# A change to a kernel

A Trainium2 kernel in Tile. Each change is traced through the code before it is run; then its result is given, and at the end why.

## The inputs

From the reference program:

~~~python
kernel_name = 'mk_cond_resid_d1_seqx_r2_c37050'
_drawn_inputs = setup_inputs
def setup_inputs(seed: int=0):
    np.random.seed(seed)
    _w = jnp.asarray
    def _rec_inputs():
        import jax
        import jax.numpy as jnp
        _rk = jax.random.key(seed)
        x = 7.22e-05 + 1 * jax.random.normal(jax.random.fold_in(_rk, 1), (8, 512, 1024), jnp.float32)
        _lenS = 512 - jax.random.randint(jax.random.fold_in(_rk, 7), (8,), 0, max(1, 512 // 4) + 1, jnp.int32)
        _lenS2 = 512 - jax.random.randint(jax.random.fold_in(_rk, 8), (8,), 0, max(1, 512 // 4) + 1, jnp.int32)
        cond_2048 = jax.random.bernoulli(jax.random.fold_in(_rk, 11), 0.5063, (8, 1024)).astype(jnp.float32)
        return (x, cond_2048)
    x, cond_2048 = _rec_inputs()
    def _L0_cond_setup():
        import jax, jax.numpy as jnp
        import numpy as np
        NH = 8
        NEG = -1e+30
        key = jax.random.key(seed)
        k1, k2, k3, k4 = jax.random.split(key, 4)
        B, D, T = (4, 512, 1024)
        x = jax.random.normal(k1, (B, D, T), dtype=jnp.float32)
        mask = jax.random.randint(k2, (B, T), 0, 2).astype(jnp.float32)
        lim = float(np.sqrt(6.0 / (D + D)))
        Wq = jax.random.uniform(k3, (D, D), dtype=jnp.float32, minval=-lim, maxval=lim)
        Wo = jax.random.uniform(k4, (D, D), dtype=jnp.float32, minval=-lim, maxval=lim)
        return {'x': x, 'mask': mask, 'Wq': Wq, 'Wo': Wo}
    _L0_cond_all = _L0_cond_setup()
    _L0_cond_in = {k: v for k, v in _L0_cond_all.items() if k in ('Wq', 'Wo')}
    del _L0_cond_all
    return {'x': x, 'cond_2048': cond_2048, 'L0_cond_Wq': _L0_cond_in['Wq'], 'L0_cond_Wo': _L0_cond_in['Wo']}
def setup_inputs(seed=0):
    import zlib
    import numpy as np
    out = dict(_drawn_inputs(seed))
    spreads = {}
    factors = {}
    for name, (base, spread) in spreads.items():
        noise = np.random.default_rng([zlib.crc32(name.encode()), seed]).standard_normal(out[name].shape)
        drawn = base * np.exp(spread * noise) if base else spread * noise
        out[name] = jnp.asarray(drawn.astype(out[name].dtype))
    for name, factor in factors.items():
        out[name] = (out[name] * factor).astype(out[name].dtype)
    return out
~~~

## The kernel

This version passes the check below. Parts that the changes do not touch are left out, as marked.

~~~python
import math
from collections import deque
from contextlib import ExitStack
import concourse.bass as bass
import concourse.tile as tile
from concourse import mybir
from concourse.masks import make_identity
from concourse._compat import with_exitstack
F32 = mybir.dt.float32
I32 = mybir.dt.int32
AF = mybir.ActivationFunctionType
ALU = mybir.AluOpType
AX = mybir.AxisListType
PSUM = bass.MemoryType.PSUM
DRAM = bass.MemoryType.DRAM
NH = 8
NEG = -1e30
BIG = 3.0e38
Q = 32
SHORT = 544
LONG = 576
TINY = 1e-26
@with_exitstack
def attention_of_all_tokens(ctx, tc, x, mask, out, ident, wqT, woT):
    nc = tc.nc
    B, D, T = x.shape
    P = 128
    DK = D // NH
    SCALE = 1.0 / math.sqrt(DK)
    ND = D // P
    NT = T // P
    NB = 512
    NN = T // NB
    G = NB // P
    A = P // Q
    sb = ctx.enter_context(tc.tile_pool(name="gsb", bufs=2))
    ps = ctx.enter_context(tc.tile_pool(name="gps", bufs=2, space=PSUM))
    dr = ctx.enter_context(tc.tile_pool(name="gdr", bufs=2, space=DRAM))
    def bank(name):
        return ps.tile([P, NB], F32, tag="t", name=name, bufs=4)
    xs, cqs, ncs, npens = {}, {}, {}, {}
    def load_batch(b):
        xs[b] = []
        for c in range(ND):
            xt = sb.tile([P, T], F32, tag="x", name=f"x_{b}_{c}", bufs=ND)
            nc.sync.dma_start(xt, x[b, c * P : (c + 1) * P, :])
            xs[b].append(xt)
    def load_mask(b):
        cq = sb.tile([P, NT], F32, tag="cq", name=f"cq_{b}")
        with nc.allow_non_contiguous_dma(reason="a column of the mask"):
            nc.sync.dma_start(cq, mask[b].rearrange("(t p) -> p t", p=P))
        n = sb.tile([P, NB], F32, tag="nc", name=f"nc_{b}")
# ... lines 53 to 58 left out
        npen = sb.tile([P, T], F32, tag="npen", name=f"npen_{b}")
# ... lines 60 to 63 left out
    def prep_tasks(b, pr):
        nm = f"{b}_{pr}"
        qT = sb.tile([P, T], F32, tag="qT", name=f"qT_{nm}", bufs=1)
        def project(n):
            cols = slice(n * NB, (n + 1) * NB)
            pq = bank(f"pq_{nm}_{n}")
            for dc in range(ND):
                nc.tensor.matmul(
                    pq,
                    wqT[:, dc, pr * P : (pr + 1) * P],
                    xs[b][dc][:, cols],
                    start=(dc == 0),
                    stop=(dc == ND - 1),
                )
            nc.scalar.copy(qT[:, cols], pq)
            if n < NN - 1:
                return
            for h in range(2):
                rows = slice(h * DK, (h + 1) * DK)
                q2 = sb.tile([P, T], F32, tag="q2", name=f"q2_{nm}_{h}", bufs=3)
                nc.sync.dma_start(q2[0:DK, :], qT[rows, :])
                nc.sync.dma_start(q2[DK:P, 0:NB], qT[rows, NB:T])
                nc.sync.dma_start(q2[DK:P, NB:T], qT[rows, 0:NB])
                k2 = sb.tile([P, NB], F32, tag="k2", name=f"k2_{nm}_{h}", bufs=3)
                nc.gpsimd.tensor_tensor(k2, q2[:, 0:NB], ncs[b], ALU.mult)
                q2s[b, pr, h], k2s[b, pr, h] = q2, k2
        def values():
            v = sb.tile([P, T], F32, tag="v", name=f"v_{nm}", bufs=1)
            nc.vector.transpose(
                v.rearrange("p (j b) -> p b j", j=Q), qT.rearrange("p (b j) -> p b j", j=Q)
            )
            vds[b, pr] = dr.tile([P, T], F32, tag="vd", name=f"vd_{nm}", bufs=3)
            nc.sync.dma_start(vds[b, pr], v)
        return [lambda n=n: project(n) for n in range(NN)] + [values]
    vds = {}
    def spread(b, pr, h):
        if (b, pr) not in vds:
            return
        v4 = sb.tile([P, DK, T // Q], F32, tag="v4", name=f"v4_{b}_{pr}_{h}", bufs=2)
        for a in range(A):
            nc.sync.dma_start(
                v4[a * Q : (a + 1) * Q, :, :].rearrange("i (d j) b -> i d (j b)", d=2),
                vds[b, pr][h * DK : (h + 1) * DK, :].rearrange("(d i) n -> i d n", i=Q),
            )
        v4s[b, pr, h] = v4
    es, rs, sums, ris, tes, rbs, cTs, avs = {}, {}, {}, {}, {}, {}, {}, {}
    def scores(u):
        b, pr, h, c = u
        nm = "%d_%d_%d_%d" % u
        q2, k2 = q2s[b, pr, h], k2s[b, pr, h]
        s = ps.tile([P, T], F32, tag="s", name=f"s_{nm}")
# ... lines 115 to 123 left out
        if c == 0:
            sums[b, pr, h] = sb.tile([P, NT], F32, tag="sum", name=f"sum_{nm}")
            rs[b, pr, h] = sb.tile([P, T // Q, NT, Q], F32, tag="r", name=f"r_{nm}")
        e = sb.tile([P, T], F32, tag="e", name=f"e_{nm}", bufs=3)
        least = sb.tile([P, 1], F32, tag="least", name=f"least_{nm}", bufs=4)
# ... lines 129 to 134 left out
        es[u] = e
    def turn(u):
        b, pr, h, c = u
        nc.vector.transpose(
            rs[b, pr, h][:, :, c, :], es.pop(u).rearrange("p (b j) -> p b j", j=Q)
        )
    def invert(head):
        ris[head] = sb.tile([P, NT], F32, tag="ri", name="ri_%d_%d_%d" % head)
        nc.vector.reciprocal(ris[head], sums.pop(head))
    def shares(head):
        b, pr, h = head
# ... lines 146 to 149 left out
        rt = sb.tile([NT, P], F32, tag="rt", name=f"rt_{nm}")
        nc.scalar.copy(rt, pt[:NT, :P])
        row = dr.tile([NT, P], F32, tag="row", name=f"row_{nm}")
        nc.sync.dma_start(row, rt)
        if h == 0:
            rbs[b, pr] = sb.tile([P, T], F32, tag="rb", name=f"rb_{nm}", bufs=1)
# ... lines 156 to 159 left out
    def attend(head, part):
        b, pr, h = head
# ... lines 162 to 180 left out
        if h == 0:
            tes[b, pr] = [
                sb.tile([P, NT, A, Q], F32, tag=f"te{m}", name=f"te{m}_{nm}", bufs=1)
                for m in range(2)
            ]
            cTs[b, pr] = [
                sb.tile([P, NB], F32, tag="cT", name=f"cT_{nm}_{n}", bufs=10) for n in range(NN)
# ... lines 188 to 207 left out
    def output(b, ec, n):
        nm = f"{b}_{ec}_{n}"
        cols = slice(n * NB, (n + 1) * NB)
        xr = sb.tile([P, NB], F32, tag="xr", name=f"xr_{nm}")
        nc.sync.dma_start(xr, x[b, ec * P : (ec + 1) * P, cols])
        po = bank(f"po_{nm}")
        for dc in range(ND):
            nc.tensor.matmul(
                po,
                woT[:, dc, ec * P : (ec + 1) * P],
                cTs[b, dc][n],
                start=(dc == 0),
                stop=(dc == ND - 1),
            )
        o = sb.tile([P, NB], F32, tag="o", name=f"o_{nm}")
        nc.scalar.copy(o, po)
        nc.gpsimd.tensor_tensor(o, o, xr, ALU.add)
        nc.scalar.dma_start(out[b, ec * P : (ec + 1) * P, cols], o)
# ... lines 226 to 270 left out
def attention_of_kept_tokens(ctx, tc, x, mask, wq, wo, out, ident, wqT, woT, verdict, flag):
    nc = tc.nc
    B, D, T = x.shape
    P = 128
    DK = D // NH
    SCALE = 1.0 / math.sqrt(DK)
    ND = D // P
    NT = T // P
    NB = 512
    NN = T // NB
    G = NB // P
    A = P // Q
    NQ = 4
    NC = -(-LONG // P)
    LAST = NC - 1
    LP = LAST * P
    W = NC * P
    assert LP < SHORT < LONG == LP + DK and DK == P // 2
    NK = KH = END = 0
    sizes, places = [], []
    def fit_to(n):
        nonlocal NK, KH, END
        NK, KH, END = n, n // 2, n - LP
        assert DK % END == 0
        sizes[:] = [P] * LAST + [END]
        places[:] = [slice(END + c * P, END + (c + 1) * P) for c in range(LAST)] + [slice(0, END)]
    sb = ctx.enter_context(tc.tile_pool(name="fsb", bufs=2))
    ps = ctx.enter_context(tc.tile_pool(name="fps", bufs=2, space=PSUM))
    dr = ctx.enter_context(tc.tile_pool(name="fdr", bufs=2, space=DRAM))
    keep = ctx.enter_context(tc.tile_pool(name="keep", bufs=1))
    count = keep.tile([P, LONG], F32, name="count")
    zero = keep.tile([1, D], F32, name="zero")
    quadrant = keep.tile([P, A], F32, name="quadrant")
    within = keep.tile([P, Q], F32, name="within")
    key = keep.tile([P, NC], F32, name="key")
    kept = keep.tile([P, B], F32, name="kept")
    origin = keep.tile([P, B, NT], I32, name="origin")
    placed = keep.tile([P, B, NT], F32, name="placed")
    block_origin = keep.tile([P, B, NT], I32, name="block_origin")
    pads = keep.tile([P, B, NC], F32, name="pads")
    pens = keep.tile([P, B, NC], F32, name="pens")
    low = keep.tile([P, 2, LAST], F32, name="low")
    lowest = keep.tile([P, DK], F32, name="lowest")
    sums = [keep.tile([P, 2, LAST], F32, name=f"sums_{i}") for i in range(2)]
    ends = [keep.tile([P, 2], F32, name=f"ends_{i}") for i in range(2)]
    rings = [keep.tile([P, W], F32, name=f"qT_{i}") for i in range(4)]
    lacks = keep.tile([P, B], F32, name="lacks")
    ris = [keep.tile([P, Q], F32, name=f"ris_{i}") for i in range(2)]
    homes = [keep.tile([B * NT, P], F32, name=f"home_{i}") for i in range(2)]
    seen = {}
    ranks = dr.tile([B * NT, P], F32, name="ranks", bufs=1)
    def bank(name):
        return ps.tile([P, NB], F32, tag="t", name=name, bufs=4)
    weights = {}
    xs, xbars, xmeans, xds, xins, xcs, parts, searches = {}, {}, {}, {}, {}, {}, {}, {}
    stores = [[], []]
    def load_batch(b, queue=None):
        features = x[b].rearrange("(p d) t -> d p t", d=ND)
        xs[b] = []
        for r in range(NN):
            xs[b].append(sb.tile([P, ND, NB], F32, tag="x", name=f"x_{b}_{r}", bufs=NN))
            for d in range(ND):
                (queue or nc.sync).dma_start(
                    xs[b][r][:, d, :], features[d][..., r * NB : (r + 1) * NB]
                )
    def queries_of(b):
        parts[b] = sb.tile([P, KH], F32, tag="part", name=f"part_{b}")
        for r in range(2):
            rows = slice(r * DK, (r + 1) * DK)
            nc.gpsimd.tensor_scalar(
                parts[b][rows, :],
                count[rows, r * KH : (r + 1) * KH],
                kept[rows, b : b + 1],
                None,
                ALU.is_lt,
            )
    def turn_first(i):
        r, at = divmod(i * P, NB)
        pt = bank(f"xt_0_{i}")
        for d in range(ND):
            nc.tensor.transpose(pt[:, d * P : (d + 1) * P], xs[0][r][:, d, at : at + P], ident)
        if i == 0:
            xds[0] = dr.tile([T + 1, D], F32, tag="xd_0", name="xd_0", bufs=1)
            nc.gpsimd.dma_start(xds[0][T : T + 1, :], zero)
        tag = "oc" if i < NC else "xin"
        xt = sb.tile([P, D], F32, tag=tag, name=f"xt_0_{i}", bufs=NC)
        nc.scalar.copy(
            xt.rearrange("p (a d f) -> p a d f", a=A, d=ND),
            pt.rearrange("p (d a f) -> p a d f", d=ND, a=A),
        )
        nc.gpsimd.dma_start(xds[0][i * P : (i + 1) * P, :], xt)
    def mean_first():
        xbars[0] = keep.tile([P, ND, NN], F32, name="xbar_0")
        for r in range(NN):
            nc.vector.tensor_reduce(xbars[0][:, :, r], xs[0][r], axis=AX.X, op=ALU.add)
    def turn(b, i):
        n = T // NQ
        r, at = divmod(i * n, NB)
        if i == 0:
            xds[b] = dr.tile([T + 1, D], F32, tag="xd", name=f"xd_{b}")
            nc.sync.dma_start(xds[b][T : T + 1, :], zero)
        xt = sb.tile([P, n // Q, P], F32, tag="xt", name=f"xt_{b}_{i}", bufs=2)
        nc.vector.transpose(
            xt.rearrange("p k (d f) -> p k d f", d=ND),
            xs[b][r][:, :, at : at + n].rearrange("p d (k t) -> p k d t", t=Q),
        )
        def store():
            for a in range(A):
                to = xds[b][i * n : (i + 1) * n, a * P : (a + 1) * P]
                nc.sync.dma_start(
                    to.rearrange("(k t) c -> t k c", t=Q), xt[a * Q : (a + 1) * Q, :, :]
                )
        stores[1].append(store)
    def add_features(b, i):
        r, d = divmod(i, ND)
        if i == 0:
            xbars[b] = sb.tile([P, ND, NN], F32, tag="xbar", name=f"xbar_{b}")
        junk = sb.tile([P, NB], F32, tag="junka", name=f"junka_{b}_{i}", bufs=1)
        nc.scalar.activation(junk, xs[b][r][:, d, :], AF.Copy, accum_out=xbars[b][:, d, r : r + 1])
    def mean_of(b):
        total = sb.tile([P, ND], F32, tag="total", name=f"total_{b}")
        nc.vector.tensor_tensor(total, xbars[b][:, :, 0], xbars[b][:, :, 1], ALU.add)
        xmeans[b] = sb.tile([P, ND, A], F32, tag="mean", name=f"mean_{b}")
        nc.vector.tensor_tensor(
            xmeans[b],
            total.unsqueeze(2).to_broadcast([P, ND, A]),
            quadrant.unsqueeze(1).to_broadcast([P, ND, A]),
            ALU.mult,
        )
    def place_ranks(b):
        rank = sb.tile([P, T], F32, tag="rank", name=f"rank_{b}", bufs=1)
        found = sb.tile([P, NC], F32, tag="found", name=f"found_{b}")
        if b:
            source = sb.tile([P, NC], I32, tag="source", name=f"source_{b}")
        else:
            source = keep.tile([P, NC], I32, name="source_0")
        searches[b] = rank, found, source
    def load_ranks(b, queue=None):
        place_ranks(b)
        (queue or nc.sync).dma_start(
            searches[b][0],
            ranks[b * NT : (b + 1) * NT, :].rearrange("c p -> (c p)").partition_broadcast(P),
        )
    def search(b, i):
        rank, found, source = searches[b]
        junk = sb.tile([P, T], F32, tag="junk", name=f"junk_{b}_{i}", bufs=1)
        col = slice(i, i + 1)
        n = T - i * P
        nc.vector.tensor_scalar(
            junk[:, :n], rank[:, i * P :], key[:, col], 0.0, ALU.is_le, ALU.add, accum_out=found[:, col]
        )
        nc.vector.tensor_scalar(
            source[:, col], found[:, col], float(i * P), float(T), ALU.add, ALU.min
        )
    def gather(b, i):
        n = sizes[i]
        if i == 0:
            xins[b] = []
        xin = sb.tile([P, D], F32, tag="xin", name=f"xin_{b}_{i}", bufs=NC)
        nc.gpsimd.indirect_dma_start(
            out=xin[:n, :],
            out_offset=None,
            in_=xds[b],
            in_offset=bass.IndirectOffsetOnAxis(ap=searches[b][2][:n, i : i + 1], axis=0),
        )
        xins[b].append(xin)
# ... lines 437 to 449 left out
    def put_mean(b):
        xcs[b] = sb.tile([P, ND, NK], F32, tag="xc", name=f"xc_{b}", bufs=1)
        pm = bank(f"mean_{b}")
        for d in range(ND):
            nc.tensor.matmul(
                pm[d * Q : (d + 1) * Q, :A], within, xmeans[b][:, d, :], start=True, stop=True
            )
        nc.scalar.mul(xcs[b][:, :, NK - 1], pm[:, :A], 1.0 / T)
    qTs, vs, tops, biases = {}, {}, {}, {}
    def project(pair, hf):
        b, pr = pair
        nm = f"{b}_{pr}"
        if hf == 0:
            qTs[pair] = rings[pr % 4]
        qT = qTs[pair]
        cols = slice(hf * KH, (hf + 1) * KH)
        pq = bank(f"pq_{nm}_{hf}")
        for d in range(ND):
            nc.tensor.matmul(
                pq[:, :KH],
                wqT[:, d, pr * P : (pr + 1) * P],
                xcs[b][:, d, cols],
                start=(d == 0),
                stop=(d == ND - 1),
            )
        n = KH - hf
        nc.scalar.copy(qT[:, hf * KH : hf * KH + n], pq[:, :n])
        if hf == 1:
            nc.scalar.copy(
                qT[:, NK:W].rearrange("p (r k) -> p r k", k=END),
                pq[:, KH - END : KH].unsqueeze(1).to_broadcast([P, (W - NK) // END, END]),
            )
    turned = {}
    def turn_values(pair):
        nm = "%d_%d" % pair
        qT = qTs[pair]
        turned[pair] = []
        for at, n in ((0, LAST), (LAST, 1)):
            pt = bank(f"v_{nm}_{at}")
            for i in range(n):
                c = at + i
                nc.tensor.transpose(
                    pt[:, i * P : (i + 1) * P], qT[:, c * P : (c + 1) * P], ident
                )
            turned[pair].append((at, n, pt))
    def copy_values(pair):
        v = sb.tile([P, NC, P], F32, tag="v", name="v_%d_%d" % pair, bufs=4)
        for at, n, pt in turned.pop(pair):
            nc.scalar.copy(
                v[:, at : at + n, :], pt[:, : n * P].rearrange("p (c d) -> p c d", d=P)
            )
        vs[pair] = v
    def values(pair):
        turn_values(pair)
        copy_values(pair)
    def lengths_of(pair):
        nm = "%d_%d" % pair
        sq = sb.tile([P, NC, P], F32, tag="sq", name=f"sq_{nm}", bufs=1)
        nc.scalar.activation(sq, vs[pair], AF.Square)
        lengths = sb.tile([P, 2 * NC], F32, tag="len", name=f"len_{nm}")
# ... lines 510 to 515 left out
        tops[pair] = sb.tile([P, 1], F32, tag="top", name=f"top_{nm}")
        nc.vector.tensor_reduce(tops[pair], lengths, axis=AX.X, op=ALU.max)
    def bias_of(pair):
        b, pr = pair
        pt = bank(f"top_{b}_{pr}")
        nc.tensor.transpose(pt[:, :P], tops.pop(pair).to_broadcast([P, P]), ident)
        m = sb.tile([P, 1], F32, tag="m", name=f"m_{b}_{pr}")
        nc.vector.tensor_reduce(m, pt[:, :P], axis=AX.X, op=ALU.max)
        nc.vector.tensor_scalar(m, m, -SCALE, None, ALU.mult)
        biases[pair] = sb.tile([P, NC], F32, tag="bias", name=f"bias_{b}_{pr}")
        nc.vector.tensor_scalar(biases[pair], pens[:, b, :], m, None, ALU.add)
    es, rbs, cTs, shares = {}, {}, {}, {}
    def scores(pair, c):
# ... lines 529 to 533 left out
        if c < LAST:
            e = sb.tile([P, 2, 2, KH], F32, tag="e", name=f"e_{nm}", bufs=6)
            ss = [ps.tile([P, 2, NB], F32, tag="s", name=f"s_{nm}_{h}") for h in range(2)]
# ... lines 537 to 554 left out
        else:
            e = sb.tile([P, 1, 2, KH], F32, tag="el", name=f"el_{nm}")
            s = ps.tile([P, 2, NB], F32, tag="s", name=f"s_{nm}")
# ... lines 558 to 564 left out
            share = sb.tile([P, LAST], F32, tag="share", name=f"share_{nm}")
# ... lines 566 to 568 left out
    def add_ends(pair):
        b, pr = pair
        e = es[pair, LAST]
        for h in range(2):
            junk = sb.tile([P, T], F32, tag="junk", name=f"junk_{b}_{pr}_{h}", bufs=1)
            nc.vector.tensor_tensor_reduce(
                junk[:, :KH], e[:, 0, h, :], parts[b], 1.0, 0.0, ALU.mult, ALU.add, ends[pr % 2][:, h : h + 1]
            )
    def weigh(pair, av, c, hf, first, last):
        v, e = vs[pair], es[pair, c]
        for h in range(2):
            head = slice(h * DK, (h + 1) * DK)
            keys = slice(0, P) if c < LAST else slice(hf * DK, (hf + 1) * DK)
            nc.tensor.matmul(
                av[head, :KH],
                v[keys, c, head],
                e[keys, hf if c < LAST else 0, h, :],
                start=(c == first),
                stop=(c == last),
            )
    avs = {}
    def attend_short(pair):
        nm = "%d_%d" % pair
        avs[pair] = [bank(f"av_{nm}_{hf}") for hf in range(2)]
        cTs[pair] = sb.tile([P, NK], F32, tag="cT", name=f"cT_{nm}", bufs=ND + 3)
        for hf in range(2):
            weigh(pair, avs[pair][hf], LAST, hf, LAST, LAST - 1)
    def attend_half(pair, hf):
        av = avs[pair][hf]
        for c in range(LAST):
            weigh(pair, av, c, hf, LAST, LAST - 1)
        nc.scalar.copy(cTs[pair][:, hf * KH : (hf + 1) * KH], av[:, :KH])
    def attend_last(pair):
        nm = "%d_%d" % pair
        inv = inverses(pair)
        cTs[pair] = sb.tile([P, NK], F32, tag="cT", name=f"cT_{nm}", bufs=ND + 3)
# ... lines 605 to 614 left out
    def spread(pair, inv):
        rb = rbs[pair] = sb.tile([P, W], F32, tag="rb", name="rb_%d_%d" % pair)
        for at, n in ((0, LAST), (LAST, 1)):
# ... lines 618 to 629 left out
        b, pr = pair
# ... lines 631 to 642 left out
    def invert(pair):
        b, pr = pair
        inverses(pair)
        ri = ris[pr % 2]
        rt = sb.tile([P, Q], F32, tag="rt", name=f"rt_{b}_{pr}")
        nc.vector.transpose(rt, ri)
        row = dr.tile([2, NC, A, Q], F32, tag="row", name=f"row_{b}_{pr}")
# ... lines 650 to 653 left out
        rb = sb.tile([P, W], F32, tag="rb", name=f"rb_{b}_{pr}")
# ... lines 655 to 660 left out
    def sum_last(pair):
        rb = rbs[pair]
        end = rb[:, LP : LP + DK]
        nc.vector.tensor_tensor(end, end, rb[:, LP + DK : W], ALU.add)
        nc.vector.tensor_tensor(lowest, lowest, end, ALU.min)
        nc.vector.tensor_scalar(end, end, TINY, None, ALU.max)
        nc.vector.reciprocal(end, end)
    def contexts(pair):
        sum_last(pair)
        cT, rb = cTs[pair], rbs.pop(pair)
        nc.vector.tensor_tensor(cT, cT, rb[:, :NK], ALU.mult)
        nc.vector.tensor_copy(cT[:, NK - 1 : NK], qTs.pop(pair)[:, W - 1 : W])
    ods, gs, xrs = {}, {}, {}
    copies = []
    def output(b, i, wait=False):
        n = sizes[i]
        if i == 0:
            ods[b] = dr.tile([NK, D], F32, tag="od", name=f"od_{b}")
        po = bank(f"po_{b}_{i}")
        parts = P // n
        w = D // parts
        for pr in range(ND):
            for k in range(parts):
                nc.tensor.matmul(
                    po[k * n : (k + 1) * n, :w],
                    cTs[b, pr][:, i * P : i * P + n],
                    woT[:, pr, k * w : (k + 1) * w],
                    start=(pr == 0),
                    stop=(pr == ND - 1),
                )
        def copy():
            oc = sb.tile([P, D], F32, tag="oc", name=f"oc_{b}_{i}", bufs=NC)
            nc.scalar.copy(oc[:, :w], po[:, :w])
            for k in range(parts):
                nc.gpsimd.dma_start(
                    ods[b][places[i], k * w : (k + 1) * w], oc[k * n : (k + 1) * n, :w]
                )
        if wait:
            copies.append(copy)
        else:
            copy()
    partials = {}
    def begin_output(b, i):
        n = sizes[i]
        po = bank(f"pa_{b}_{i}")
        for pr in range(ND - 1):
# ... lines 707 to 713 left out
        pa = sb.tile([P, D], F32, tag="xin", name=f"pa_{b}_{i}", bufs=NC)
        nc.scalar.copy(pa[:n, :], po[:n, :])
        partials[i] = pa
    def end_output(b, i):
        n = sizes[i]
        if i == 0:
            ods[b] = dr.tile([NK, D], F32, tag="od", name=f"od_{b}")
# ... lines 721 to 728 left out
        oc = sb.tile([P, D], F32, tag="oc", name=f"oc_{b}_{i}", bufs=NC)
        nc.vector.tensor_tensor(oc[:n, :], po[:n, :], partials[i][:n, :], ALU.add)
        nc.sync.dma_start(ods[b][places[i], :], oc[:n, :])
    def place_blocks(half):
        for a in range(half * A // 2, (half + 1) * A // 2):
            for j in range(A):
                nc.vector.tensor_copy(
                    block_origin[a * Q : (a + 1) * Q, :, j::A],
                    placed[j * Q : (j + 1) * Q, :, a * (NT // A) : (a + 1) * (NT // A)],
                )
    def in_blocks(t):
        return t.rearrange("(k f) (a n) -> a f k n", f=Q, a=A)
    def load_rest(b):
        xr = sb.tile([P, D // Q, T // A], F32, tag="xr", name=f"xr_{b}", bufs=1)
        for a in range(A):
            nc.sync.dma_start(xr[a * Q : (a + 1) * Q, :, :], in_blocks(x[b])[a])
        xrs[b] = xr
    def finish_blocks(b, i):
        o = sb.tile([P, D // Q, Q], F32, tag="o", name=f"o_{b}_{i}", bufs=2)
        nc.vector.transpose(o.rearrange("p k t -> p (k t)"), gs[b, i])
        xr = xrs[b]
        to = xr[:, :, i * Q : (i + 1) * Q]
        nc.vector.tensor_tensor(to, o, to, ALU.add)
        n = NT if b + 2 < B else G
        if (i + 1) % n == 0:
            cols = slice((i + 1 - n) * Q, (i + 1) * Q)
            def store():
                for a in range(A):
                    nc.sync.dma_start(
                        in_blocks(out[b])[a][:, :, cols], xr[a * Q : (a + 1) * Q, :, cols]
                    )
            stores[0].append(store)
    def fetch_last(b):
        for i in range(NT):
            tag, bufs = ("xin", NC) if i < NC else ("g", NT)
            g = sb.tile([P, D], F32, tag=tag, name=f"g_{b}_{i}", bufs=bufs)
            rows = min(NK, END + (i + 1) * P)
            nc.gpsimd.indirect_dma_start(
                out=g,
                out_offset=None,
                in_=ods[b][0:rows, :],
                in_offset=bass.IndirectOffsetOnAxis(ap=origin[:, b, i : i + 1], axis=0),
            )
            gs[b, i] = g
    def keep_step(pair, c):
        step = sb.tile([1, 1], F32, tag="step", name="step_%d_%d_%d" % (*pair, c))
        nc.gpsimd.tensor_copy(step, es[pair, c][0:1, 0, 0, 0:1])
    def fetch(b, i):
        g = sb.tile([P, D], F32, tag="g", name=f"g_{b}_{i}", bufs=NT)
        nc.gpsimd.indirect_dma_start(
            out=g,
            out_offset=None,
            in_=ods[b],
            in_offset=bass.IndirectOffsetOnAxis(ap=block_origin[:, b, i : i + 1], axis=0),
        )
        gs[b, i] = g
    def finish_tokens(b, i):
        r, at = divmod(i * P, NB)
        xr = xs[b][r][:, :, at : at + P]
        pt = bank(f"o_{b}_{i}")
        for d in range(ND):
            nc.tensor.transpose(pt[:, d * P : (d + 1) * P], gs[b, i][:, d::ND], ident)
        nc.vector.tensor_tensor(xr, pt.rearrange("p (d t) -> p d t", d=ND), xr, ALU.add)
        nc.scalar.dma_start(
            out[b, :, i * P : (i + 1) * P].rearrange("(p d) t -> p d t", d=ND), xr
        )
    def issue_stores():
        for store in stores[1]:
            store()
        stores[1] = stores[0]
        stores[0] = []
    pairs = [(b, pr) for b in range(B) for pr in range(ND)]
    def slots_of(p):
        b, pr = pairs[p]
        todo = [[] for _ in range(NC)]
        before = pairs[p - 1] if 0 < p < len(pairs) - 1 else None
# ... lines 805 to 818 left out
        late = p == 2
# ... lines 820 to 849 left out
    def load_weights(w, nm, queue=None):
        ws = []
        for e in range(ND):
            t = sb.tile([P, D], F32, tag="g", name=f"{nm}_{e}", bufs=NT)
            (queue or nc.sync).dma_start(t, w[e * P : (e + 1) * P, :])
            ws.append(t)
        return ws
    def order_columns(w, nm):
        ws = []
        for e in range(ND):
            t = sb.tile([P, D], F32, tag="g", name=f"{nm}_in_order_{e}", bufs=NT)
            nc.scalar.copy(
                t.rearrange("p (a d f) -> p a d f", a=A, d=ND),
                w[e].rearrange("p (a f d) -> p a d f", a=A, d=ND),
            )
            ws.append(t)
        return ws
    def turn_weights(wT, nm, d):
        pt = bank(f"{nm}_t{d}")
        for e in range(ND):
            nc.tensor.transpose(
                pt[:, e * P : (e + 1) * P], weights[nm][e][:, d * P : (d + 1) * P], ident
            )
        nc.scalar.copy(wT[:, d, :], pt)
    def early():
        BC = B * NT
        mrow = keep.tile([BC, P], F32, name="mrow")
# ... lines 877 to 880 left out
        ones = keep.tile([P, P], F32, name="ones")
        nc.gpsimd.memset(ones, 1.0)
        upto = keep.tile([P, P], F32, name="upto")
        before = keep.tile([BC, B, NT], F32, name="before")
        same = keep.tile([BC, B], F32, name="same")
        def where(t, src, pattern, op, base, mult):
            nc.gpsimd.affine_select(
                t, src, pattern=pattern, compare_op=op, fill=0.0, base=base, channel_multiplier=mult
            )
# ... lines 890 to 912 left out
        totals = keep.tile([BC, 2], F32, name="totals")
        spread = keep.tile([BC, 2, P], F32, name="spread")
        odd = keep.tile([BC, P], F32, name="odd")
# ... lines 916 to 922 left out
        mcol = keep.tile([P, BC], F32, name="mcol")
        nc.scalar.copy(mcol, pt[:, :BC])
        pr = bank("rank_t")
# ... lines 926 to 932 left out
        rank = keep.tile([BC, P], F32, name="rank_row")
# ... lines 934 to 937 left out
        for r in range(NN):
# ... lines 939 to 949 left out
            if r == 0:
                for i in range(NT):
                    turn_first(i)
        nc.vector.tensor_scalar(key[DK:P, LAST:NC], key[DK:P, LAST:NC], float(-DK), None, ALU.add)
        nc.vector.tensor_copy(kept, pk[:, 0:B])
        most = keep.tile([P, 2], F32, name="most")
        nc.vector.tensor_scalar(most[:, 1:2], pk[:, B : B + 1], float(T), None, ALU.mult)
        nc.vector.tensor_reduce(most[:, 0:1], kept, axis=AX.X, op=ALU.max)
        nc.vector.tensor_tensor(most[:, 0:1], most[:, 0:1], most[:, 1:2], ALU.add)
        nc.vector.tensor_scalar(verdict, most[:, 0:1], float(2 * T), None, ALU.min)
        nc.vector.memset(low, 1.0)
        nc.vector.memset(lowest, 1.0)
        nc.vector.memset(flag, 1)
        for b in range(B):
            nc.vector.tensor_scalar(pads[:, b, :], key, kept[:, b : b + 1], None, ALU.is_ge)
        nc.vector.tensor_scalar(pens, pads, NEG, None, ALU.mult)
        mean_first()
        for i in range(NC):
            search(0, i)
    def place_all():
        BC = B * NT
        mrow, rank = seen["mrow"], seen["rank"]
        home, wrap = homes
        nc.vector.tensor_scalar(home, rank, float(-NK), None, ALU.add)
        nc.vector.tensor_tensor(home, home, mrow, ALU.mult)
        nc.vector.tensor_scalar(home, home, float(NK - 1 + END), None, ALU.add)
        nc.vector.tensor_scalar(wrap, home, float(NK), float(-NK), ALU.is_ge, ALU.mult)
        nc.vector.tensor_tensor(home, home, wrap, ALU.add)
    def turn_places():
        BC = B * NT
        pt = bank("home_t")
        nc.tensor.transpose(pt[:, :BC], homes[0], ident[:BC, :BC])
        nc.vector.tensor_copy(placed, pt[:, :BC].rearrange("p (b c) -> p b c", c=NT))
        nc.vector.tensor_copy(origin, placed)
    def late(n):
        fit_to(n)
        nc.vector.tensor_scalar(lacks, kept, float(-NK), None, ALU.add)
        weights["wq"] = order_columns(load_weights(wq, "wq"), "wq")
        mean_of(0)
# ... lines 989 to 991 left out
        for qT in rings:
            nc.gpsimd.memset(qT[:, NK - 1 : NK], 0.0)
        load_batch(1, nc.gpsimd)
        load_ranks(1, nc.gpsimd)
        put_mean(0)
        for i in range(NC):
            collect(0, i)
            if i < ND:
                turn_weights(wqT, "wq", i)
        weights["wo"] = load_weights(wo, "wo", nc.gpsimd)
        for hf in range(2):
            project(pairs[0], hf)
# ... lines 1004 to 1008 left out
        TURN = [(0, 0), (0, 1), (0, 3), (1, 0)]
        TURN_LATER = [(0, 2), (0, 4), (1, 0), (1, 1)]
        FEATURES = {(r, k): (r * G + k - 1, *((r * G + 3,) if k == 3 else ())) for r in range(NN) for k in (1, 2, 3)}
        SEARCH = {(2, 1): (0,), (2, 2): (1,), (2, 3): (2,), (2, 4): (3,), (3, 0): (4,)}
        LATER = {(1, 1): (0,), (1, 2): (1,), (1, 3): (2, 3), (1, 4): (4,)}
        GATHER = {(1, 3): (0, 1), (1, 4): (2, 3, 4)}
        GATHER_LATER = {(1, 4): (0, 1, 2), (2, 0): (3,), (2, 1): (4,)}
        FETCH = {
# ... lines 1017 to 1025 left out
        FINISH = {
# ... lines 1027 to 1034 left out
        FETCH_SOON = {**FETCH, (1, 3): (6,), (1, 4): (7,), (2, 0): (), (2, 1): ()}
        FINISH_SOON = {**FINISH, (1, 4): (6, 7), (2, 2): (), (2, 3): ()}
        FETCH_LAST = {(2, k): (k,) for k in range(NC)} | {(3, k): (NC + k,) for k in range(NT - NC)}
        FINISH_LAST = {(3, 2): (0, 1), (3, 3): (2, 3), (3, 4): (4,)}
        for p, pair in enumerate(pairs):
            b, pr = pair
            before = pairs[p - 1] if p else None
            todo = slots_of(p)
            for k, c in enumerate(order):
                scores(pair, c)
                if k == (4 if p == ND - 1 else 3) and p + 1 < len(pairs):
                    bias_of(pairs[p + 1])
                if k == 0 and p + 1 < len(pairs) and pairs[p + 1] in turned:
                    copy_values(pairs[p + 1])
                if k == 0:
                    for copy in copies:
                        copy()
                    copies.clear()
                if k == 1:
                    add_ends(pair)
                if k == 0 and before:
                    if p + 1 < len(pairs):
                        invert(before)
                    else:
                        inv = inverses(before)
                if p + 1 == len(pairs):
                    if k == 1:
                        spread(before, inv)
                        contexts(before)
                elif k == 4 and before:
                    contexts(before)
                if b + 1 < B:
                    at = TURN if b else TURN_LATER
                    if (pr, k) in at:
                        turn(b + 1, at.index((pr, k)))
                    for i in FEATURES.get((pr, k), ()):
                        add_features(b + 1, i)
                    if pr == 1 and k == 4:
                        mean_of(b + 1)
                    for i in () if b else LATER.get((pr, k), ()):
                        search(b + 1, i)
                    if pr == 0 and k == 1:
                        queries_of(b + 1)
                    for i in (GATHER if b else GATHER_LATER).get((pr, k), ()):
                        keep_step(pair, c)
                        gather(b + 1, i)
                if b + 2 < B:
                    if pr == 3 and k == 0:
                        load_batch(b + 2)
                    if pr == 1 and k == 4:
                        load_ranks(b + 2)
                    for i in SEARCH.get((pr, k), ()):
                        search(b + 2, i)
                if (pr, k) == ((3, 4) if b + 1 < B else (2, 4)) and b > 0:
                    load_rest(b - 1)
                if b > 1:
                    for i in (FETCH if b + 1 < B else FETCH_SOON).get((pr, k), ()):
                        keep_step(pair, c)
                        fetch(b - 2, i)
                if b + 1 == B:
                    for i in FETCH_LAST.get((pr, k), ()):
                        keep_step(pair, c)
                        fetch(b - 1, i)
                if p == 0 and k == 1:
                    place_all()
                if p == 1 and k == 4:
                    turn_places()
                if p == ND - 1 and k < 2:
                    place_blocks(k)
                if b > 1:
                    for i in (FINISH if b + 1 < B else FINISH_SOON).get((pr, k), ()):
                        finish_blocks(b - 2, i)
                if b + 1 == B:
                    for i in FINISH_LAST.get((pr, k), ()):
                        finish_blocks(b - 1, i)
                for task in todo[k]:
                    task()
                issue_stores()
            if p + 2 == len(pairs):
# ... lines 1114 to 1123 left out
        worst = sb.tile([P, 2], F32, tag="worst", name="worst")
# ... lines 1125 to 1131 left out
        one = sb.tile([1, 1], F32, tag="one", name="one")
# ... lines 1133 to 1141 left out
def turn_all_weights(ctx, tc, weights, ident):
    nc = tc.nc
    P, ND, D = weights[0][1].shape
    sb = ctx.enter_context(tc.tile_pool(name="wsb", bufs=2 * ND))
    ps = ctx.enter_context(tc.tile_pool(name="wps", bufs=2, space=PSUM))
    for k, (w, wT) in enumerate(weights):
        rows = []
        for e in range(ND):
            t = sb.tile([P, D], F32, tag="w", name=f"w_{k}_{e}")
            nc.sync.dma_start(t, w[e * P : (e + 1) * P, :])
            rows.append(t)
        for d in range(ND):
            pt = ps.tile([P, D], F32, tag="wt", name=f"wt_{k}_{d}")
            for e in range(ND):
                nc.tensor.transpose(
                    pt[:, e * P : (e + 1) * P], rows[e][:, d * P : (d + 1) * P], ident
                )
            nc.scalar.copy(wT[:, d, :], pt)
# ... lines 1160 to 1168 left out
):
    nc = tc.nc
    B, D, T = x.shape
    P = 128
    ND = D // P
    const = ctx.enter_context(tc.tile_pool(name="const", bufs=1))
    ident = const.tile([P, P], F32, name="ident")
    wqT = const.tile([P, ND, D], F32, name="wqT")
    woT = const.tile([P, ND, D], F32, name="woT")
    verdict = const.tile([P, 1], I32, name="verdict")
    flag = const.tile([1, 1], I32, name="flag")
    with ExitStack() as pools:
        early, late = attention_of_kept_tokens(
            pools, tc, x, mask, wq, wo, out, ident, wqT, woT, verdict, flag
        )
        with tc.manual_schedule():
            early()
        fit = nc.values_load(verdict[0:1, 0:1], min_val=0, max_val=2 * T)
        with tc.If(fit < SHORT) as short:
            with tc.manual_schedule():
                late(SHORT)
        with short.Else():
            with tc.If(fit < LONG):
                with tc.manual_schedule():
                    late(LONG)
    again = nc.values_load(flag[0:1, 0:1], min_val=0, max_val=1)
    with tc.If(again > 0):
        turn_all_weights(tc, [(wq, wqT), (wo, woT)], ident)
        attention_of_all_tokens(tc, x, mask, out, ident, wqT, woT)
_INS = ['x', 'cond_2048', 'L0_cond_Wq', 'L0_cond_Wo']
_OUTS = [((8, 512, 1024), 'float32')]
def kernel(**inputs):
    import numpy as _np
    import concourse.bacc as _bacc
    import concourse.tile as _tile
    from concourse import mybir as _mybir
    from concourse.bass_utils import run_bass_kernel_spmd as _run
    nc = _bacc.Bacc("TRN2", target_bir_lowering=False, num_devices=1)
    arrays, args = {}, []
    for name in _INS:
        a = _np.ascontiguousarray(inputs[name])
        arrays[f"in_{name}_dram"] = a
        args.append(nc.dram_tensor(f"in_{name}_dram", a.shape, _mybir.dt.from_np(a.dtype), kind="ExternalInput").ap())
    for i, (shape, dtype) in enumerate(_OUTS):
        dt = _mybir.dt.from_np(_np.dtype(dtype))
        args.append(nc.dram_tensor(f"out_{i}_dram", shape, dt, kind="ExternalOutput").ap())
# ... lines 1215 to 1220 left out
~~~

## The check

Each version is built for the chip and then run in the instruction-level simulator with its race detector on. The run must end, and the outputs must be finite and agree with the reference within bounds. A version can fail by a data race, a semaphore race, a deadlock, NaN or inf, wrong values, a read of memory that it has not written, or a refusal by the build. The simulator fills memory that was never written with NaN and refuses most reads of bytes that still belong to an earlier tile. Tile gives a tile its slot at its first write; tiles of one tag take their slots in the order in which the code first writes them, while other ready work may be reordered; a deadlock over slots is found when the kernel is built. The race detector takes semaphore waits and drains, with what follows from them, as order. Queue order serves between TensorE's matmuls and transposes, except in the row-tile case below; on another engine it does not order a compute instruction's write after an earlier compute instruction's read, whatever the distance. It also counts as data races, when nothing orders them, two engines on one PSUM bank and 32-partition quadrant, reads included; two matmuls from different row tiles of one tiling mode into one bank and quadrant; and two Pool instructions in which different Q7 cores both read or both write the same 16 partitions, the cores being counted from each operand's start partition. A wait on an engine's compute instruction covers its earlier compute instructions. Most reads of SBUF or PSUM bytes last written under another tensor's name are refused, padding included.

## Change 1, to the kernel above

~~~diff
--- before.py
+++ after.py
@@ -324,15 +324,19 @@
     weights = {}
     xs, xbars, xmeans, xds, xins, xcs, parts, searches = {}, {}, {}, {}, {}, {}, {}, {}
     stores = [[], []]
+    def load_piece(b, i, queue=None):
+        r, d = divmod(i, ND)
+        if i == 0:
+            xs[b] = []
+        if d == 0:
+            xs[b].append(sb.tile([P, ND, NB], F32, tag="x", name=f"x_{b}_{r}", bufs=NN))
+        (queue or nc.sync).dma_start(
+            xs[b][r][:, d, :],
+            x[b].rearrange("(p d) t -> d p t", d=ND)[d][..., r * NB : (r + 1) * NB],
+        )
     def load_batch(b, queue=None):
-        features = x[b].rearrange("(p d) t -> d p t", d=ND)
-        xs[b] = []
-        for r in range(NN):
-            xs[b].append(sb.tile([P, ND, NB], F32, tag="x", name=f"x_{b}_{r}", bufs=NN))
-            for d in range(ND):
-                (queue or nc.sync).dma_start(
-                    xs[b][r][:, d, :], features[d][..., r * NB : (r + 1) * NB]
-                )
+        for i in range(NN * ND):
+            load_piece(b, i, queue)
     def queries_of(b):
         parts[b] = sb.tile([P, KH], F32, tag="part", name=f"part_{b}")
         for r in range(2):
@@ -351,14 +355,14 @@
             nc.tensor.transpose(pt[:, d * P : (d + 1) * P], xs[0][r][:, d, at : at + P], ident)
         if i == 0:
             xds[0] = dr.tile([T + 1, D], F32, tag="xd_0", name="xd_0", bufs=1)
-            nc.gpsimd.dma_start(xds[0][T : T + 1, :], zero)
+            nc.sync.dma_start(xds[0][T : T + 1, :], zero)
         tag = "oc" if i < NC else "xin"
         xt = sb.tile([P, D], F32, tag=tag, name=f"xt_0_{i}", bufs=NC)
         nc.scalar.copy(
             xt.rearrange("p (a d f) -> p a d f", a=A, d=ND),
             pt.rearrange("p (d a f) -> p a d f", d=ND, a=A),
         )
-        nc.gpsimd.dma_start(xds[0][i * P : (i + 1) * P, :], xt)
+        nc.sync.dma_start(xds[0][i * P : (i + 1) * P, :], xt)
     def mean_first():
         xbars[0] = keep.tile([P, ND, NN], F32, name="xbar_0")
         for r in range(NN):
@@ -671,7 +675,7 @@
         nc.vector.tensor_tensor(cT, cT, rb[:, :NK], ALU.mult)
         nc.vector.tensor_copy(cT[:, NK - 1 : NK], qTs.pop(pair)[:, W - 1 : W])
     ods, gs, xrs = {}, {}, {}
-    copies = []
+    copies, rests = [], deque()
     def output(b, i, wait=False):
         n = sizes[i]
         if i == 0:
@@ -738,11 +742,10 @@
                 )
     def in_blocks(t):
         return t.rearrange("(k f) (a n) -> a f k n", f=Q, a=A)
-    def load_rest(b):
-        xr = sb.tile([P, D // Q, T // A], F32, tag="xr", name=f"xr_{b}", bufs=1)
-        for a in range(A):
-            nc.sync.dma_start(xr[a * Q : (a + 1) * Q, :, :], in_blocks(x[b])[a])
-        xrs[b] = xr
+    def load_rest(b, a):
+        if a == 0:
+            xrs[b] = sb.tile([P, D // Q, T // A], F32, tag="xr", name=f"xr_{b}", bufs=1)
+        nc.sync.dma_start(xrs[b][a * Q : (a + 1) * Q, :, :], in_blocks(x[b])[a])
     def finish_blocks(b, i):
         o = sb.tile([P, D // Q, Q], F32, tag="o", name=f"o_{b}_{i}", bufs=2)
         nc.vector.transpose(o.rearrange("p k t -> p (k t)"), gs[b, i])
@@ -752,12 +755,15 @@
         n = NT if b + 2 < B else G
         if (i + 1) % n == 0:
             cols = slice((i + 1 - n) * Q, (i + 1) * Q)
-            def store():
-                for a in range(A):
-                    nc.sync.dma_start(
-                        in_blocks(out[b])[a][:, :, cols], xr[a * Q : (a + 1) * Q, :, cols]
-                    )
-            stores[0].append(store)
+            def store(a):
+                nc.sync.dma_start(
+                    in_blocks(out[b])[a][:, :, cols], xr[a * Q : (a + 1) * Q, :, cols]
+                )
+            for a in range(A):
+                if n == NT:
+                    rests.append(lambda a=a: store(a))
+                else:
+                    stores[0].append(lambda a=a: store(a))
     def fetch_last(b):
         for i in range(NT):
             tag, bufs = ("xin", NC) if i < NC else ("g", NT)
@@ -966,6 +972,7 @@
         mean_first()
         for i in range(NC):
             search(0, i)
+        mean_of(0)
     def place_all():
         BC = B * NT
         mrow, rank = seen["mrow"], seen["rank"]
@@ -984,8 +991,7 @@
     def late(n):
         fit_to(n)
         nc.vector.tensor_scalar(lacks, kept, float(-NK), None, ALU.add)
-        weights["wq"] = order_columns(load_weights(wq, "wq"), "wq")
-        mean_of(0)
+        weights["wq"] = order_columns(load_weights(wq, "wq", nc.gpsimd), "wq")
         for i in range(NC):
             gather(0, i)
         queries_of(0)
@@ -1006,7 +1012,8 @@
         project(pairs[1], 0)
         order = [LAST, *range(LAST)]
         bias_of(pairs[0])
-        TURN = [(0, 0), (0, 1), (0, 3), (1, 0)]
+        TURN = [(3, 1), (3, 3), (0, 0), (0, 2)]
+        LOAD = {(1, 3): (0, 1), (1, 4): (2, 3), (2, 0): (4,), (2, 1): (5,), (2, 2): (6,), (2, 3): (7,)}
         TURN_LATER = [(0, 2), (0, 4), (1, 0), (1, 1)]
         FEATURES = {(r, k): (r * G + k - 1, *((r * G + 3,) if k == 3 else ())) for r in range(NN) for k in (1, 2, 3)}
         SEARCH = {(2, 1): (0,), (2, 2): (1,), (2, 3): (2,), (2, 4): (3,), (3, 0): (4,)}
@@ -1035,7 +1042,9 @@
         FETCH_SOON = {**FETCH, (1, 3): (6,), (1, 4): (7,), (2, 0): (), (2, 1): ()}
         FINISH_SOON = {**FINISH, (1, 4): (6, 7), (2, 2): (), (2, 3): ()}
         FETCH_LAST = {(2, k): (k,) for k in range(NC)} | {(3, k): (NC + k,) for k in range(NT - NC)}
-        FINISH_LAST = {(3, 2): (0, 1), (3, 3): (2, 3), (3, 4): (4,)}
+        FINISH_LAST = {(3, 3): (0, 1), (3, 4): (2, 3, 4)}
+        REST = {(3, 2): (0,), (3, 3): (1,), (3, 4): (2,)}
+        REST_LAST = {(2, 3): (0,), (2, 4): (1,), (3, 0): (2,), (3, 1): (3,)}
         for p, pair in enumerate(pairs):
             b, pr = pair
             before = pairs[p - 1] if p else None
@@ -1065,7 +1074,7 @@
                     contexts(before)
                 if b + 1 < B:
                     at = TURN if b else TURN_LATER
-                    if (pr, k) in at:
+                    if pr < 2 and (pr, k) in at:
                         turn(b + 1, at.index((pr, k)))
                     for i in FEATURES.get((pr, k), ()):
                         add_features(b + 1, i)
@@ -1079,14 +1088,19 @@
                         keep_step(pair, c)
                         gather(b + 1, i)
                 if b + 2 < B:
-                    if pr == 3 and k == 0:
-                        load_batch(b + 2)
+                    if pr == 3 and (pr, k) in TURN:
+                        turn(b + 2, TURN.index((pr, k)))
+                    for i in LOAD.get((pr, k), ()):
+                        load_piece(b + 2, i)
                     if pr == 1 and k == 4:
                         load_ranks(b + 2)
                     for i in SEARCH.get((pr, k), ()):
                         search(b + 2, i)
-                if (pr, k) == ((3, 4) if b + 1 < B else (2, 4)) and b > 0:
-                    load_rest(b - 1)
+                if b > 1 and (pr, k) == (0, 0):
+                    load_rest(b - 2, A - 1)
+                if b > 0:
+                    for i in (REST if b + 1 < B else REST_LAST).get((pr, k), ()):
+                        load_rest(b - 1, i)
                 if b > 1:
                     for i in (FETCH if b + 1 < B else FETCH_SOON).get((pr, k), ()):
                         keep_step(pair, c)
@@ -1110,6 +1124,8 @@
                 for task in todo[k]:
                     task()
                 issue_stores()
+                if rests:
+                    rests.popleft()()
             if p + 2 == len(pairs):
                 attend_short(pair)
                 for hf in range(2):
@@ -1184,13 +1200,13 @@
         with tc.manual_schedule():
             early()
         fit = nc.values_load(verdict[0:1, 0:1], min_val=0, max_val=2 * T)
-        with tc.If(fit < SHORT) as short:
-            with tc.manual_schedule():
-                late(SHORT)
-        with short.Else():
+        with tc.If(fit > SHORT - 1) as over:
             with tc.If(fit < LONG):
                 with tc.manual_schedule():
                     late(LONG)
+        with over.Else():
+            with tc.manual_schedule():
+                late(SHORT)
     again = nc.values_load(flag[0:1, 0:1], min_val=0, max_val=1)
     with tc.If(again > 0):
         turn_all_weights(tc, [(wq, wqT), (wo, woT)], ident)
~~~

### Trace

1. The diff, in order.
   - `load_piece`: `load_batch` is split into eight DMAs; tag `x`, `bufs=NN`=2.
   - `turn_first`: stores to `xds[0]` move from the gpsimd queue to sync.
   - `rests`: a new deque beside `copies`.
   - `load_rest(b, a)`: one DMA per quadrant into `xr` (tag `xr`, `bufs=1`).
   - `finish_blocks`: stores become one lambda per quadrant, put in `rests` or `stores[0]`.
   - `early`: `mean_of(0)` is added after the searches; tags `total` and `mean`, pool `sb`, default `bufs=2`.
   - `late`: `mean_of(0)` is removed; `wq` loads on gpsimd.
   - Tables `TURN`, `LOAD`, `FINISH_LAST`, `REST`, `REST_LAST`, with their guards in the loop.
   - One `rests.popleft()()` per slot.
   - Branches: `late(LONG)` is now traced first, under `fit > SHORT - 1`, and `late(SHORT)` second, in the Else.

2. Do the `x` pieces overwrite a live tile? With NN=2 and ND=4, `divmod(i, 4)` gives r=0 for i=0..3 and r=1 for 4..7. Each r allocates one tile, so a batch fills both slots. In batch b, `load_piece(b+2, 0)` at (1,3) needs the slot of `xs[b+1][0]`. Its readers are features 0..3, traced by (0,3), and turns 0 and 1, at (0,2) and (0,4) when b=0 or earlier for b>0. Piece 4 at (2,0) needs `xs[b+1][1]`: features 4..7 end at (1,3), and turns 2 and 3 end at (1,1) when b=0 or (0,2) later. All precede. The last load is for batch 7 in batch 5, so `xs[7]` survives for `finish_tokens`.

3. Does each turn happen once, after its data? Batch 0 runs `TURN_LATER` for batch 1, all with pr<2. At (3,1) and (3,3) it runs `turn(2,0)` and `turn(2,1)`, which read r=0, loaded by (1,4). In batch 1, `at=TURN`; (0,0) and (0,2) give indices 2 and 3, so `turn(2,2)` and `turn(2,3)`. Gathers for batch 2 start at (1,3) of batch 1. The last turns begin in batch 5 and finish in batch 6. The `xds[b + 2]` made at (3,1) of batch b comes after `xds[b]` was gathered, in batch b-1 (`xds[0]` has its own tag). `xt` stores are issued at the end of the same slot through `stores[1]`. This is sound.

4. Are the `xr` quadrants complete and not overwritten early? In batch 1, `REST` loads `load_rest(0,0..2)` at (3,2), (3,3) and (3,4); quadrant A-1=3 follows at (0,0) of batch 2, before the finishing calls of that batch. In batch 7, (0,0) completes `load_rest(5,3)`. `FINISH_SOON` puts blocks 6 and 7 at (1,4), which queues four stores; these pop at (1,4), (2,0), (2,1) and (2,2). `REST_LAST` first writes the new `xr` at (2,3), so all readers are traced earlier. Its last quadrant is at (3,1) and the first `FINISH_LAST` entry is (3,3). The `FINISH` entries for middle batches are partly left out, so the pop times there cannot be counted. For the printed last batch, `rests` is empty before its end, so no closure leaks into the second branch from there.

5. Are the queue changes legal? `nc.sync` and `nc.gpsimd` both issue plain F32 copies here, with no cast. The Trainium skill's DMA engines page says that issuing engines share the same 16 DMA engines and that completion semaphores are the order; Tile places those from the tile dependencies. The `g` slots for `wq` keep the same order, and the scalar copies still follow. No fault follows from these hunks.

6. Does the moved mean have its inputs? `mean_first()` writes both columns of `xbars[0]` in `early` just before, and `xbars[0]` is in `keep`. `quadrant` is a `keep` tile whose writer is among left-out lines, so its place in relation to this call is not visible and is not judged.

7. Who reads the moved mean, and in which branch? `mean_of(0)` now runs once and sets `xmeans[0] = sb.tile([P, ND, A], F32, tag="mean", name=f"mean_{b}")`. `put_mean(0)` reads `xmeans[b][:, d, :]` inside `late`. `late` is traced twice, so `mean_0` has accessors in the `late(LONG)` body and again in the later `late(SHORT)` body. Before the change each call of `late` made its own `mean_0`, written and read in that branch.

8. What happens to the tag's two slots? Slot count by hand:
   - `early`: `mean_0` is first written and takes the first slot.
   - `late(LONG)`, `put_mean(0)` reads it; this is not its last reader.
   - Batch 0, (1,4): `mean_of(1)` writes `mean_1` and takes the second slot.
   - Batch 1, (1,4): `mean_of(2)` writes `mean_2` and needs a slot. `mean_1` was read by `put_mean(1)` in work whose exact slot is left out; `mean_0`, next in rotation, is still held.

   A tile's release depends on all its accessors, and one accessor of `mean_0` is the `put_mean(0)` of `late(SHORT)`. That call lies in the Else, after the whole `late(LONG)` body. So the first slot cannot come free before `mean_2`, which must be scheduled before the Else is reached.

9. Could `mean_2` use the second slot instead, if `mean_1` is released? If slots were taken from any free place, `mean_1` through `mean_7` could pass through one slot, as long as each `put_mean(b)` precedes `mean_of(b+1)`. The call of `put_mean` for later batches is left out (`slots_of`), yet it must come before the first projection of batch b, so before (1,4) of that batch. Under a free-pool allocator this escape therefore exists; under rotation it does not. The same question applies to `total`, but `total_0` has no reader outside `mean_of`, so it is released normally.

10. Does the code itself show how crossing tiles are treated? Other printed tiles written in `early` and read in both bodies are kept off rotating tags: `source_0` uses `keep.tile` under `if b: ... else`, `xbars[0]` is in `keep`, and `xds[0]` has its own tag `xd_0` with `bufs=1`. `mean_0` is the one printed crossing tile left on a two-slot tag. That fits a rotation in which a tile held until the second body blocks its tag in the first.

11. Could it surface as a stale read instead? If the builder let `mean_2` take the slot in the first body, then on a run of the Else the first body is not executed and the bytes are still `mean_0`'s. The failure is thus over the slot when scheduling, not over values.

12. Weighing. The loads, turns, rests and queues close on the printed lines, with the middle `FINISH` slots unseen. The moved `mean_0` has its last reader in the Else while `mean_2` in the first body waits for its slot. This is a circular wait over slots, met when the kernel is built, before any data moves. The remaining doubt is the free-pool escape of step 9. The forecast is a deadlock.

Verdict before the run: it deadlocks (chance of passing: 15 in 100).

### Result

The version passed the check. It also gave the right result on a Trainium2 chip.

## Why change 1 passed

A near version deadlocked:

~~~text
DeadlockException: Deadlock detected!
Tile xr_6_6342 (needed by I-6343, InstDMACopy from kernel.py::748) is waiting for a slot of tag 'xr' of pool 'fsb' (bufs=1); all of that tag's slots are held by xr_5_5800.
If the tiles on a line above must be live at the same time, raise bufs= for their tag or give some of them another tag.
  line 1230, in kernel: with _tile.TileContext(nc) as tc:
~~~

From that version to this one:

~~~diff
--- before.py
+++ after.py
@@ -1043,5 +1043,7 @@
         FINISH_SOON = {**FINISH, (1, 4): (6, 7), (2, 2): (), (2, 3): ()}
         FETCH_LAST = {(2, k): (k,) for k in range(NC)} | {(3, k): (NC + k,) for k in range(NT - NC)}
-        FINISH_LAST = {(3, 2): (0, 1), (3, 3): (2, 3), (3, 4): (4,)}
+        FINISH_LAST = {(3, 3): (0, 1), (3, 4): (2, 3, 4)}
+        REST = {(3, 2): (0,), (3, 3): (1,), (3, 4): (2,)}
+        REST_LAST = {(2, 3): (0,), (2, 4): (1,), (3, 0): (2,), (3, 1): (3,)}
         for p, pair in enumerate(pairs):
             b, pr = pair
@@ -1097,8 +1099,7 @@
                 if b > 1 and (pr, k) == (0, 0):
                     load_rest(b - 2, A - 1)
-                if b > 0 and pr == (3 if b + 1 < B else 2) and k > 1:
-                    load_rest(b - 1, k - 2)
-                if b + 1 == B and (pr, k) == (3, 0):
-                    load_rest(b - 1, A - 1)
+                if b > 0:
+                    for i in (REST if b + 1 < B else REST_LAST).get((pr, k), ()):
+                        load_rest(b - 1, i)
                 if b > 1:
                     for i in (FETCH if b + 1 < B else FETCH_SOON).get((pr, k), ()):
~~~

The place that the message names is the single-slot `xr` tag in the last batch. There `FINISH_SOON` puts blocks 6 and 7 of batch 5 at (1,4). `n == NT` holds, so four quadrant stores enter `rests`. One pops at the end of each slot: (1,4), (2,0), (2,1), (2,2).

`REST_LAST = {(2, 3): (0,), ...}` makes the first write of `xr_6` one slot after the last store that reads `xr_5`. The near version called `load_rest(b - 1, k - 2)` from k=2 of pair 2, so it wrote `xr_6` at (2,2). In that slot the load stands before `rests.popleft()()`. The load needed the slot held by `xr_5`, while the remaining store came later in the order kept under `tc.manual_schedule()`. The message names exactly `xr_6`, tag `xr`, `bufs=1`, held by `xr_5`. The rule comes from code and message: where `tc.manual_schedule()` keeps an engine's order, a one-slot tile's first write on that engine must be written after its predecessor's last reader there.

`FINISH_LAST` moves to (3,3), after the last quadrant's load at (3,1).

`mean_0` does hold a slot into the Else. `mean_1` to `mean_7` can reuse the other slot, each read before the next is written. The message speaks of waiting when all slots of a tag are held.

The trace in hindsight. Step 8 went wrong: "`mean_2` needs a slot ... `mean_0`, next in rotation, is still held". Rotation was assumed without support. Step 9 had the answer, that `mean_1` through `mean_7` could pass through one slot, but treated it as a doubt. `put_mean(b)` precedes the first projection of batch b, while `mean_of(b + 1)` stands at (1,4) of that batch. So at most one later mean is held beside `mean_0`, and `bufs=2` suffices with slots taken from those that are free. Step 10 then read a slot rule into placements that other needs can explain, and step 12 called the wait circular. Step 10 also listed `xbars[0]` among the tiles read in both bodies; after the change its only printed reader is `mean_of(0)` in `early`, so it no longer crosses.

The second fault weighed, in step 11, does not exist here: `mean_0` keeps its slot, so the Else finds its bytes. Step 4 counted the four pops correctly and closed the real risk, though it did not note that only one slot separates the last pop from the new load.

To carry over. When a change spreads stores of a one-slot tile over later slots, count the trips to the last store and place the next tile's first write after it in code order. For a tile held across both branches, count the tiles simultaneously held against `bufs`, not a rotation.
